# A change to a kernel

A Trainium2 kernel in Tile. Each change is traced through the code before it is run; then its result is given, and at the end why.

## The inputs

From the reference program:

~~~python
kernel_name = 'mk_perceiver_d4_seqx_r4_ac1f24'
~~~

The reference program's inputs, by name, type and shape:

~~~text
x: float32 [16, 64, 256]
ctx_768: float32 [16, 1024, 192]
mask_BxS2_bk0: bool [16, 1024]
L0_xattn_Wq: float32 [256, 256]
L0_xattn_Wk: float32 [256, 192]
L0_xattn_Wv: float32 [256, 192]
L0_xattn_Wo: float32 [256, 256]
L0_attn_ln_w: float32 [256]
L0_attn_ln_b: float32 [256]
L0_attn_in_proj_w: float32 [1288, 256]
L0_attn_conv_w: float32 [768, 4]
L0_attn_conv_b: float32 [768]
L0_attn_dt_bias: float32 [8]
L0_attn_A_log: float32 [8]
L0_attn_D: float32 [8]
L0_attn_norm_w: float32 [512]
L0_attn_out_proj_w: float32 [256, 512]
L0_ffn_gate_w: float32 [8, 256]
L0_ffn_up_w: float32 [8, 256, 256]
L0_ffn_up_b: float32 [8, 256]
L0_ffn_down_w: float32 [8, 256, 256]
L0_ffn_down_b: float32 [8, 256]
L0_ffn_sh_up_w: float32 [256, 256]
L0_ffn_sh_up_b: float32 [256]
L0_ffn_sh_down_w: float32 [256, 256]
L0_ffn_sh_down_b: float32 [256]
L1_xattn_Wq: float32 [256, 512]
L1_xattn_Wk: float32 [192, 512]
L1_xattn_Wv: float32 [192, 512]
L1_xattn_Wo: float32 [512, 256]
L1_xattn_bo: float32 [256]
L1_attn_norm_w: float32 [256]
L1_attn_in_proj_w: float32 [1024, 256]
L1_attn_in_proj_b: float32 [1024]
L1_attn_conv_w: float32 [512, 512, 4]
L1_attn_conv_b: float32 [512]
L1_attn_out_proj_w: float32 [256, 512]
L1_attn_out_proj_b: float32 [256]
L1_attn_A_log: float32 [512, 16]
L1_attn_D_param: float32 [512]
L1_attn_dt: float32 [512]
L1_attn_B_param: float32 [512, 16]
L1_attn_C_param: float32 [512, 16]
L1_ffn_gate_w: float32 [8, 256]
L1_ffn_w1: float32 [8, 256, 1024]
L1_ffn_b1: float32 [8, 1024]
L1_ffn_w2: float32 [8, 1024, 256]
L1_ffn_b2: float32 [8, 256]
L2_xattn_Wq: float32 [256, 512]
L2_xattn_Wk: float32 [192, 512]
L2_xattn_Wv: float32 [192, 512]
L2_xattn_Wo: float32 [512, 256]
L2_xattn_bo: float32 [256]
L2_attn_in_proj_w: float32 [1024, 256]
L2_attn_conv_w: float32 [512, 1, 4]
L2_attn_conv_b: float32 [512]
L2_attn_x_proj_w: float32 [48, 512]
L2_attn_dt_proj_w: float32 [512, 16]
L2_attn_dt_proj_b: float32 [512]
L2_attn_A_log: float32 [512, 16]
L2_attn_D: float32 [512]
L2_attn_norm_w: float32 [512]
L2_attn_out_proj_w: float32 [256, 512]
L2_ffn_gate_w: float32 [8, 256]
L2_ffn_correction_bias: float32 [8]
L2_ffn_Wg: float32 [8, 256, 128]
L2_ffn_Wu: float32 [8, 256, 128]
L2_ffn_Wd: float32 [8, 128, 256]
L2_ffn_Wg_s: float32 [256, 128]
L2_ffn_Wu_s: float32 [256, 128]
L2_ffn_Wd_s: float32 [128, 256]
L3_xattn_ln_x_g: float32 [192]
L3_xattn_ln_x_b: float32 [192]
L3_xattn_ln_l_g: float32 [256]
L3_xattn_ln_l_b: float32 [256]
L3_xattn_qn_g: float32 [64]
L3_xattn_kn_g: float32 [64]
L3_xattn_Wq: float32 [256, 256]
L3_xattn_Wkv: float32 [512, 192]
L3_xattn_Wlkv: float32 [512, 256]
L3_xattn_Wo: float32 [256, 256]
L3_xattn_bo: float32 [256]
L3_attn_Wq: float32 [256, 256]
L3_attn_Wk: float32 [256, 256]
L3_attn_Wv: float32 [256, 256]
L3_attn_Wo: float32 [256, 256]
L3_ffn_wg: float32 [256, 8]
L3_ffn_w1: float32 [8, 256, 1024]
L3_ffn_b1: float32 [8, 1024]
L3_ffn_w2: float32 [8, 1024, 256]
L3_ffn_b2: float32 [8, 256]
~~~

## The kernel

This version passes the check below. Parts that the changes do not touch are left out, as marked.

~~~python
from contextlib import ExitStack
import concourse.bass as bass
import concourse.tile as tile
from concourse import bass_utils, mybir
from concourse._compat import with_exitstack
from concourse.masks import make_identity
F32 = mybir.dt.float32
U8 = mybir.dt.uint8
AF = mybir.ActivationFunctionType
ALU = mybir.AluOpType
AX = mybir.AxisListType
PSUM = bass.MemoryType.PSUM
P = 128
B, TQ, D = 16, 64, 256
N = B * TQ
NT = N // P
S, C = 1024, 192
C1 = C - P
NKC = S // P
class Table:
    def __init__(self, *entries):
        self.at, self.n = {}, 0
# ... lines 23 to 41 left out
def bc(ap, axis, n):
    ap = ap.unsqueeze(axis)
    shape = list(ap.shape)
    shape[axis] = n
    return ap.to_broadcast(shape)
class Queue:
    def __init__(self, then, engine):
        self.then, self.engine = then, engine
# ... lines 50 to 55 left out
class Net:
    def __init__(self, ctx, tc, a):
# ... lines 58 to 61 left out
        self.resid = ctx.enter_context(tc.tile_pool(name="resid", bufs=1))
        self.wpool = ctx.enter_context(tc.tile_pool(name="w", bufs=5))
        self.small = ctx.enter_context(tc.tile_pool(name="small", bufs=2))
# ... lines 65 to 79 left out
        self.xnT = self.resid.tile([P, 2, N], F32, name="xnT")
# ... lines 81 to 115 left out
    def add_row(self, name, pool):
        lo, hi = ROWS.at[name]
        row = pool.tile([P, D], F32, name="row")
        self.nc.scalar.dma_start(out=row, in_=self.a["prow"][:, lo:hi].to_broadcast([P, D]))
        order = mybir.DependencyInfo(mybir.DependencyClass.NoSync, mybir.DependencyReason.DATA)
        for t in range(NT):
            ins = self.nc.gpsimd.tensor_tensor(self.X[:, t, :], self.X[:, t, :], row, ALU.add)
            self.tc.add_manual_dep(ins.ins, self.last_root.ins.name, order, reason="after the norm")
# ... lines 124 to 130 left out
    def in_order(self, ins, engine="pe"):
# ... lines 132 to 140 left out
    def mm(self, out, lhsT, rhs, start=True, stop=True):
        self.in_order(self.nc.tensor.matmul(out, lhsT=lhsT, rhs=rhs, start=start, stop=stop))
    def tr(self, out, in_):
        self.in_order(self.nc.tensor.transpose(out, in_, self.ident))
    def copy(self, i, out, in_):
        if i % 2 == 0:
            self.nc.vector.tensor_copy(out, in_)
        else:
            self.nc.scalar.copy(out, in_)
# ... lines 150 to 155 left out
    def layernorm(self, dst, src, eps=1e-5, twice=None, then=None):
        nc = self.nc
        st = self.small.tile([P, NT, 6], F32, tag="st", name="st")
# ... lines 159 to 203 left out
    def ctx_sigma(self, b, cx):
        nc = self.nc
        st = self.small.tile([P, NKC, 6], F32, tag="st", name="st")
# ... lines 207 to 214 left out
        nc.vector.tensor_reduce(nm, ps, AX.X, ALU.max, negate=True)
        nc.scalar.activation(out, ps, AF.Exp, bias=nm, accum_out=sm)
        nc.vector.reciprocal(sm, sm)
        nc.vector.tensor_scalar(out, out, sm, None, ALU.mult)
    def transpose_keys(self, dst, pr, pool):
        for jh in range(2):
            pt = pool.tile([P, 512], F32, tag="t", name="pst")
# ... lines 222 to 225 left out
    def xattn_direct(self, L):
        nc, tc, a = self.nc, self.tc, self.a
        dve, act = self.queue("dve", nc.vector), self.queue("act", nc.scalar)
        H = 16
        wq = self.w(a[f"{L}_Wq"].rearrange("(k p) n -> p k n", p=P), [P, 2, D], "wq")
        wk = self.w(a[f"{L}_Wk"].rearrange("(k p) n -> p k n", p=P), [P, 2, D], "wk")
        wv = self.w(a[f"{L}_Wv"].rearrange("(k p) n -> p k n", p=P), [P, 2, D], "wv")
        wo = self.w(a[f"{L}_Wo"].rearrange("(k p) n -> p k n", p=P), [P, 4, D], "wo")
        with ExitStack() as es:
            one = es.enter_context(tc.tile_pool(name=f"{L}one", bufs=1))
            two = es.enter_context(tc.tile_pool(name=f"{L}two", bufs=2))
            thr = es.enter_context(tc.tile_pool(name=f"{L}thr", bufs=3))
            ps_s = es.enter_context(tc.tile_pool(name=f"{L}ps_s", bufs=2, space=PSUM))
            ps_t = es.enter_context(tc.tile_pool(name=f"{L}ps_t", bufs=3, space=PSUM))
            ps_o = es.enter_context(tc.tile_pool(name=f"{L}ps_o", bufs=1, space=PSUM))
            own = one.tile([P, 2], F32, name="own")
# ... lines 242 to 245 left out
            vs = []
# ... lines 247 to 251 left out
            qb = one.tile([P, 2, B, 2, TQ], F32, name="qb")
            for g in range(2):
                for m in range(2):
# ... lines 255 to 259 left out
                    src = ps.rearrange("p (b q) -> p b q", q=TQ)
# ... lines 261 to 265 left out
            def project(b, piece):
# ... lines 267 to 271 left out
                if piece < 2:
# ... lines 273 to 275 left out
                    for n in range(2):
                        rows = slice(n * 64, (n + 1) * 64)
# ... lines 278 to 281 left out
                else:
# ... lines 283 to 288 left out
                    for i in range(2):
                        for n in range(2):
                            rows, jj = slice(n * 64, (n + 1) * 64), 2 * jh + i
# ... lines 292 to 303 left out
            def scores(b, c):
                pss = [ps_s.tile([P, S], F32, tag="s", name="pss") for _ in range(2)]
                m = c // 2
                for n in range(2):
                    cols = slice(n * 512, (n + 1) * 512)
                    for e in range(2):
                        r = ((2 * c + e) % 4) * 32
                        ql = qb[r : r + 32, m, b].rearrange("p h q -> p (h q)")
# ... lines 312 to 317 left out
            def exps(ps, nm):
                pr = thr.tile([P, S], F32, tag="pr", name="pr", bufs=4)
                sm = self.small.tile([P, 1], F32, tag="sm", name="sm", bufs=4)
                act.activation(pr, ps, AF.Exp, bias=nm, accum_out=sm)
                return pr, sm
# ... lines 323 to 325 left out
            def transposes(dst, pr):
                for jh, copy in enumerate((dve.tensor_copy, act.copy)):
                    pt = ps_t.tile([P, 512], F32, tag="t", name="pst")
# ... lines 329 to 357 left out
            pss = scores(0, 0)
# ... lines 359 to 362 left out
            for i, (b, c) in enumerate(steps):
# ... lines 364 to 366 left out
                if ahead:
                    pss = scores(*ahead)
                    nms[0] = least(pss[0])
                pT = thr.tile([P, NKC, 2, P], F32, tag="pT", name="pT")
# ... lines 371 to 394 left out
    def xattn_folded(self, L):
        nc, tc, a = self.nc, self.tc, self.a
        H, DK = 8, 64
        wq = self.w(a[f"{L}_Wq"].rearrange("(k p) n -> p k n", p=P), [P, 2, 512], "wq")
        wkT = self.w(a[f"{L}_WkT"].rearrange("(k p) n -> p k n", p=P), [P, 4, 2 * P], "wkT")
        wv = self.w(a[f"{L}_Wv"].rearrange("(k p) n -> p k n", p=P), [P, 2, 512], "wv")
# ... lines 401 to 403 left out
        with ExitStack() as es:
            one = es.enter_context(tc.tile_pool(name=f"{L}one", bufs=1))
            two = es.enter_context(tc.tile_pool(name=f"{L}two", bufs=2))
            thr = es.enter_context(tc.tile_pool(name=f"{L}thr", bufs=3))
            ps_s = es.enter_context(tc.tile_pool(name=f"{L}ps_s", bufs=2, space=PSUM))
            ps_t = es.enter_context(tc.tile_pool(name=f"{L}ps_t", bufs=2, space=PSUM))
# ... lines 410 to 413 left out
            def queries(g, m):
                tok = slice(g * T, (g + 1) * T)
                qT = qTs[m] = two.tile([P, T], F32, tag="qT", name="qT")
                ps = ps_t.tile([P, T], F32, tag="t", name="psq")
                for k in range(2):
                    self.mm(ps, wq[:, k, m * P : (m + 1) * P], self.xnT[:, k, tok], k == 0, k == 1)
                nc.scalar.mul(qT, ps, float(DK**-0.5))
            def fold(g, m):
# ... lines 422 to 424 left out
                pss = [ps_s.tile([P, 1024], F32, tag="s", name="psqw") for _ in range(2)]
# ... lines 426 to 448 left out
                pTs[b] = two.tile([P, NKC, 512], F32, tag="pT", name="pT")
            def scores(b, r):
# ... lines 451 to 455 left out
                ql = [qw[:, i, b % G, 2 * r : 2 * r + 2, :].rearrange("p h q -> p (h q)") for i in range(2)]
# ... lines 457 to 459 left out
                for n in range(2):
                    cols, rows = slice(n * 512, (n + 1) * 512), slice(n * 64, (n + 1) * 64)
                    self.mm(ps[:, cols], ql[1][rows], c1[rows, :], False, True)
                pr = thr.tile([P, S], F32, tag="pr", name="pr")
                self.softmax(pr, ps)
                return pr
            def values(b, r):
# ... lines 467 to 471 left out
                for j in (2 * r, 2 * r + 1):
                    rows = slice((j % 2) * 64, (j % 2 + 1) * 64)
# ... lines 474 to 505 left out
            pr = scores(0, 0)
            for i, (b, r) in enumerate(steps):
# ... lines 508 to 532 left out
                pr = nxt
# ... lines 534 to 538 left out
    def mamba2(self):
# ... lines 540 to 542 left out
        HD, NH, T = 64, 8, TQ
# ... lines 544 to 549 left out
        with ExitStack() as es:
# ... lines 551 to 555 left out
            upto, after = (one.tile([P, T], F32, name=n) for n in ("upto", "after"))
# ... lines 557 to 585 left out
            pss, accs = {}, {}
# ... lines 587 to 602 left out
            def taps(c):
                src = pss[c].rearrange("p (b t) -> p b t", t=T)
# ... lines 605 to 694 left out
            tile_ps = es.enter_context(tc.tile_pool(name=f"{L}ps", bufs=1, space=PSUM))
# ... lines 696 to 698 left out
            def scores(t):
                tok = slice(t * P, (t + 1) * P)
# ... lines 701 to 728 left out
            def transposed(t):
                pt = tile_ps.tile([P, 512], F32, tag="t", name="pt")
# ... lines 731 to 793 left out
    def mamba_conv(self):
# ... lines 795 to 802 left out
        with ExitStack() as es:
# ... lines 804 to 808 left out
            row = one.tile([P, D], F32, name="row")
# ... lines 810 to 878 left out
            def toeplitz(i, more):
                T = two.tile([P, TB, TQ], F32, tag="T", name="T", bufs=4)
# ... lines 881 to 927 left out
    def mamba1(self):
# ... lines 929 to 931 left out
        NS, G, TK, LAG = 16, 2, 512, 3
        NG = NS // G
# ... lines 934 to 937 left out
        with ExitStack() as es:
# ... lines 939 to 956 left out
            pss, accs = {}, {}
# ... lines 958 to 971 left out
            def taps(c):
                src = pss[c].rearrange("p (b t) -> p b t", t=TQ)
# ... lines 974 to 1008 left out
            for c in range(4):
# ... lines 1010 to 1012 left out
                ):
                    tc.add_manual_dep(ins.ins, self.last_root.ins.name, order, reason="after the norm")
            for dA in dAs:
                ins = nc.gpsimd.memset(dA, 0.0)
                tc.add_manual_dep(ins.ins, self.last_root.ins.name, order, reason="after the norm")
# ... lines 1018 to 1056 left out
            def decays(i):
                hf, g, c = units[i]
                src = dls[c][:, hf * TK : (hf + 1) * TK].rearrange("p (b s) -> p b s", s=TQ)[:, :, 1:]
# ... lines 1060 to 1091 left out
            for c in range(4):
# ... lines 1093 to 1095 left out
                for hf in range(2):
                    pt = mid.tile([P, 512], F32, tag="m", name="ptd")
# ... lines 1098 to 1109 left out
            thr = es.enter_context(tc.tile_pool(name=f"{L}thr", bufs=3))
# ... lines 1111 to 1134 left out
            def add(i, n):
                hf, g, c = units[i]
                tok = slice(hf * TK, (hf + 1) * TK)
# ... lines 1138 to 1145 left out
            def roots(hf):
                pf = ps_f.tile([P, 512], F32, tag="f", name="pf")
                for t in range(4):
                    tok = slice((4 * hf + t) * P, (4 * hf + t + 1) * P)
# ... lines 1150 to 1193 left out
    def xattn3(self):
# ... lines 1195 to 1197 left out
        H, KT = 4, NKC + 1
        KEYS = KT * P
# ... lines 1200 to 1203 left out
        with ExitStack() as es:
# ... lines 1205 to 1208 left out
            ps_s = es.enter_context(tc.tile_pool(name=f"{L}ps_s", bufs=1, space=PSUM))
            d_off = dram.tile([B, KEYS], F32, name="d_off")
            mask8 = two.tile([B, S], U8, tag="pr", name="mask8")
            nc.scalar.dma_start(out=mask8, in_=a["mask"])
            off = two.tile([B, S], F32, tag="pr", name="off")
# ... lines 1214 to 1243 left out
            qb = one.tile([P, 2, B, 2, TQ], F32, name="qb")
# ... lines 1245 to 1247 left out
            same = one.tile([P, P], F32, name="same")
            nc.gpsimd.memset(same, 0.0)
            for h in range(2):
                r = slice(h * 64, (h + 1) * 64)
# ... lines 1252 to 1254 left out
            for i in range(2):
                for lst, nm in ((kks, "kk"), (vvs, "vv")):
                    x = one.tile([P, KT, H, 64], F32, name=f"{nm}{i}")
                    nc.gpsimd.memset(x[64 - 64 * i : 128 - 64 * i, NKC], 0.0)
                    lst.append(x)
            ctxs, offs, kvl, st, late = {}, {}, {}, {}, []
            def square(x, n):
                sq = two.tile([P, 2 * H, 64], F32, tag="sq", name="sq")
                act.activation(sq[:, : n * H].rearrange("p (j h) d -> p j h d", j=n), x, AF.Square)
                return x, n, sq
            def roots(x, n, sq):
                rn = self.small.tile([P, 2 * H], F32, tag="rnk", name="rnk", bufs=6)
                r = rn[:, : n * H]
                dve.tensor_reduce(r, sq[:, : n * H], AX.X, ALU.add)
                nc.gpsimd.tensor_scalar(r, r, 1.0 / 64, 1e-16, ALU.mult, ALU.max)
                nc.gpsimd.tensor_tensor(r, r, self.mhalf[:, : n * H], ALU.pow)
                late.append((x, r.rearrange("p (j h) -> p j h", j=n)))
            def scale():
                x, r = late.pop(0)
                dve.tensor_tensor(x, x, bc(r, 3, 64), ALU.mult)
# ... lines 1275 to 1278 left out
            def latents(b):
                own = slice(b % 2 * 64, b % 2 * 64 + 64)
                if b % 2 == 0:
                    pl = mid.tile([P, 512], F32, tag="m", name="pkl")
                    for k in range(2):
                        self.mm(pl, self.xnT[:, k, b * TQ : b * TQ + P], wl[:, k, :], k == 0, k == 1)
                    kvl[0] = two.tile([P, 512], F32, tag="kvl", name="kvl")
                    act.copy(kvl[0], pl)
                for i, dst in enumerate((kks[b % 2], vvs[b % 2])):
                    nc.gpsimd.tensor_copy(
                        dst[own, NKC].rearrange("p h d -> p (h d)"), kvl[0][own, i * D : (i + 1) * D]
                    )
                return kks[b % 2][:, NKC : NKC + 1]
            def project(b, j):
# ... lines 1293 to 1298 left out
                for n in range(2):
                    r = slice(n * 64, (n + 1) * 64)
# ... lines 1301 to 1315 left out
            def keys_T(b):
                kk = kks[b % 2]
                st["kT"] = kT = one.tile([P, 2, KEYS], F32, tag="kT", name="kT")
                pts = [[mid.tile([P, 512], F32, tag="m", name="ptk") for _ in range(2)] for _ in range(2)]
                last = mid.tile([P, 512], F32, tag="m", name="ptl")
                def move(c, j):
                    pt, at = (last, c) if j == NKC else (pts[c][j // 4], j % 4)
                    self.tr(
                        pt[:, at * P : (at + 1) * P], kk[:, j, 2 * c : 2 * c + 2, :].rearrange("p h d -> p (h d)")
# ... lines 1325 to 1330 left out
                act.copy(kT[:, :, S:], last[:, : 2 * P].rearrange("p (c k) -> p c k", c=2))
                for c in range(2):
                    for j in (3, 7):
                        move(c, j)
                        j0 = j // 4 * 4
                        act.copy(kT[:, c, j0 * P : (j0 + 4) * P], pts[c][j // 4])
            def scores(b, c):
                if c == 0:
                    st["sums"] = self.small.tile([P, 2], F32, tag="sums", name="sums")
                ps = ps_s.tile([P, 3 * 512], F32, tag="s", name="pss")
                ql = qb[:, c, b].rearrange("p h q -> p (h q)")
                for n0 in range(0, KEYS, 512):
                    cols = slice(n0, min(n0 + 512, KEYS))
                    self.mm(ps[:, cols], ql, st["kT"][:, c, cols])
                pr = two.tile([P, KEYS], F32, tag="pr", name="pr")
                nm = self.small.tile([P, 1], F32, tag="nm", name="nm", bufs=4)
                dve.tensor_tensor_reduce(pr, ps[:, :KEYS], offs[b], 1.0, 3e38, ALU.add, ALU.min, nm)
                act.activation(pr, pr, AF.Exp, bias=nm, scale=-1.0, accum_out=st["sums"][:, c : c + 1])
                return pr
            def probs_T(c, pr):
                pT = two.tile([P, KT, P], F32, tag="pT", name="pT")
                for j0 in range(0, KT, 4):
                    pt = mid.tile([P, 512], F32, tag="m", name="ptp")
                    m = min(4, KT - j0)
                    for j in range(m):
                        self.tr(pt[:, j * P : (j + 1) * P], pr[:, (j0 + j) * P : (j0 + j + 1) * P])
                    src = pt[:, : m * P].rearrange("p (j q) -> p j q", q=P)
                    if c == 1 and j0 == 4:
                        dve.tensor_copy(pT[:, j0 : j0 + m], src)
                    else:
                        act.copy(pT[:, j0 : j0 + m], src)
                return pT
            def values(b, c, pT):
                if c == 0:
                    st["po"] = mid.tile([P, 512], F32, tag="m", name="po")
                for j in range(KT):
                    for h in range(2):
                        self.mm(
                            st["po"][h * 64 : (h + 1) * 64, c * TQ : (c + 1) * TQ],
                            vvs[b % 2][:, j, 2 * c + h, :],
                            pT[:, j, h * TQ : (h + 1) * TQ],
# ... lines 1372 to 1374 left out
            def diag():
                ri = self.small.tile([P, 2], F32, tag="ri2", name="ri2")
                dve.reciprocal(ri, st["sums"])
                rd = two.tile([P, 2, TQ], F32, tag="rd", name="rd")
                nc.gpsimd.tensor_tensor(rd, bc(eye2, 1, 2), bc(ri, 2, TQ), ALU.mult)
                return rd
            def spread(rd):
# ... lines 1382 to 1384 left out
                act.copy(rb, pb[:, :P].rearrange("p (c q) -> p c q", c=2))
# ... lines 1386 to 1395 left out
            q = self.xn.rearrange("p t (h d) -> p t h d", h=H)
            for i in range(4):
                ps = mid.tile([P, 512], F32, tag="m", name="psq")
                for t in range(2):
                    tt = 2 * i + t
                    for k in range(2):
                        self.mm(
                            ps[:, t * D : (t + 1) * D], self.xnT[:, k, tt * P : (tt + 1) * P], wq[:, k, :], k == 0, k == 1
                        )
                act.copy(q[:, 2 * i : 2 * i + 2], ps.rearrange("p (t h d) -> p t h d", t=2, h=H))
# ... lines 1406 to 1408 left out
            for i in range(4):
                scale()
                pt = mid.tile([P, 512], F32, tag="m", name="ptq")
                for c in range(2):
                    for t in range(2):
                        self.tr(
                            pt[:, (2 * c + t) * P : (2 * c + t + 1) * P],
                            q[:, 2 * i + t, 2 * c : 2 * c + 2, :].rearrange("p h d -> p (h d)"),
                        )
                src = pt.rearrange("p (c b q) -> p c b q", c=2, b=4)
                bs = slice(4 * i, 4 * i + 4)
                dve.tensor_scalar(qb[:64, :, bs, 0, :], src[:64], gain[:64], None, ALU.mult)
                act.mul(qb[64:, :, bs, 1, :], src[64:], gain[64:])
            scale()
            self.add_row(f"{L}_bo", one)
            for b in range(B):
# ... lines 1425 to 1456 left out
                dve.tensor_tensor(
                    oT[:, :, b * TQ : (b + 1) * TQ], st["po"][:, :P].rearrange("p (c q) -> p c q", c=2), rb, ALU.mult
                )
                if more:
                    scale()
            self.set_order(False)
            self.out_proj(oT, wo, mid)
    def attn3(self):
        nc, tc, a = self.nc, self.tc, self.a
        dve, act = self.queue("dve", nc.vector), self.queue("act", nc.scalar)
        L = "L3_attn"
        H, HD = 16, 16
        wqk = self.wpool.tile([P, 2, 2, D], F32, tag="w", name="wqk")
        for i, n in enumerate(("Wq", "Wk")):
            nc.gpsimd.dma_start(out=wqk[:, :, i, :], in_=a[f"{L}_{n}"].rearrange("(k p) n -> p k n", p=P))
        wv = self.w(a[f"{L}_Wv"].rearrange("(k p) n -> p k n", p=P), [P, 2, D], "wv")
        wo = self.w(a[f"{L}_Wo"].rearrange("(k p) n -> p k n", p=P), [P, 2, D], "wo")
        with ExitStack() as es:
            one = es.enter_context(tc.tile_pool(name=f"{L}one", bufs=1))
            two = es.enter_context(tc.tile_pool(name=f"{L}two", bufs=2))
            mid = es.enter_context(tc.tile_pool(name=f"{L}mid", bufs=6, space=PSUM))
            ps_s = es.enter_context(tc.tile_pool(name=f"{L}ps_s", bufs=1, space=PSUM))
            own = one.tile([P, 4], F32, name="own")
            nc.gpsimd.memset(own, 0.0)
            for h in range(4):
                nc.gpsimd.memset(own[32 * h : 32 * h + 32, h : h + 1], 1.0 / HD)
            augs, vs = [], []
            for i in range(2):
                aug = one.tile([P, 2 * H, 32], F32, name=f"aug{i}")
                nc.gpsimd.memset(aug, 0.0)
                augs.append(aug)
            for i in range(4):
                v = one.tile([P, H, HD + 1], F32, name=f"v{i}")
                nc.gpsimd.memset(v, 1.0)
                vs.append(v)
            w4 = wqk.rearrange("p k i (h d) -> p (k i h) d", d=HD)
            wm = one.tile([P, 4 * H], F32, name="wm")
            nc.vector.tensor_reduce(wm, w4, AX.X, ALU.add)
            nc.vector.tensor_scalar(wm, wm, 1.0 / HD, None, ALU.mult)
            nc.vector.tensor_tensor(w4, w4, bc(wm, 2, HD), ALU.subtract)
            self.norm_T(mid, "m")
            self.set_order(True)
            st = [{} for _ in range(NT)]
            def project(t):
                tok = slice(t * P, (t + 1) * P)
                ps = mid.tile([P, 512], F32, tag="m", name="pqk")
                for k in range(2):
                    self.mm(ps, self.xnT[:, k, tok], wqk[:, k], k == 0, k == 1)
                pv = mid.tile([P, 512], F32, tag="m", name="pv")
                for k in range(2):
                    self.mm(pv[:, :D], self.xnT[:, k, tok], wv[:, k, :], k == 0, k == 1)
                st[t]["p"] = ps, pv
            def keep(t):
                ps, pv = st[t].pop("p")
                ps3 = ps.rearrange("p (h d) -> p h d", d=HD)
                aug = augs[t % 2]
                sq = two.tile([P, 2 * H, HD], F32, tag="sq", name="sq")
                act.activation(sq, ps3, AF.Square, scale=float((HD - 1) ** -0.5))
                act.copy(aug[:, :, :HD], ps3)
                act.copy(vs[t % 4][:, :, :HD], pv[:, :D].rearrange("p (h d) -> p h d", d=HD))
                dve.tensor_reduce(aug[:, :, HD], sq, AX.X, ALU.add)
            def channels(t):
                pts = []
                for i in range(2):
                    pt = mid.tile([P, 4, P], F32, tag="m", name="pt")
                    for c in range(4):
                        h = i * H + 4 * c
                        self.tr(pt[:, c, :], augs[t % 2][:, h : h + 4, :].rearrange("p h d -> p (h d)"))
                    pts.append(pt)
                st[t]["t"] = pts
            def keys(t):
                st[t]["ka"] = two.tile([P, 4, P], F32, tag="ka", name="ka")
                act.copy(st[t]["ka"], st[t]["t"][1])
            def queries(t):
                qb = st[t]["qb"] = two.tile([P, 4, 2, 4, TQ], F32, tag="qb", name="qb")
                src = st[t].pop("t")[0].rearrange("p c (b q) -> p c b q", q=TQ)
                for h in range(2):
                    act.mul(qb[:, :, :, h, :], src, own[:, h : h + 1])
                for h in range(2, 4):
                    dve.tensor_scalar(qb[:, :, :, h, :], src, own[:, h : h + 1], None, ALU.mult)
            def scores(t):
                qb, ka = st[t].pop("qb"), st[t].pop("ka")
                ps = ps_s.tile([P, 8, 2, TQ], F32, tag="s", name="pss")
# ... lines 1540 to 1547 stand in the diff
                dve.tensor_tensor(pr, ps, bc(mx, 3, TQ), ALU.subtract)
            def exps(t):
                act.activation(st[t]["pr"], st[t]["pr"], AF.Exp)
            def probs_T(t):
                pr = st[t].pop("pr")
                pT = st[t]["pT"] = two.tile([P, 8, 2, TQ], F32, tag="pT", name="pT")
                for i, copy in enumerate((act.copy, dve.tensor_copy)):
                    pt = mid.tile([P, 4, 2, TQ], F32, tag="m", name="ptp")
                    for g in range(4):
                        self.tr(
                            pt[:, g].rearrange("p h q -> p (h q)"), pr[:, 4 * i + g].rearrange("p b k -> p (b k)")
                        )
                    copy(pT[:, 4 * i : 4 * i + 4], pt)
            def values(t):
                pT, v = st[t].pop("pT"), vs[t % 4]
                o = mid.tile([P, 512], F32, tag="m", name="o")
                o3 = o[:, : H * (HD + 1)].rearrange("p (h d) -> p h d", h=H)
                for h in range(H):
                    for b in range(2):
                        r = slice(b * 64, (b + 1) * 64)
                        self.mm(o3[r, h, :], pT[r, h // 2, h % 2, :], v[r, h, :])
                ri = two.tile([P, H], F32, tag="ri", name="ri")
                dve.reciprocal(ri, o3[:, :, HD])
                on = st[t]["on"] = two.tile([P, H, HD], F32, tag="on", name="on")
                dve.tensor_tensor(on, o3[:, :, :HD], bc(ri, 2, HD), ALU.mult)
            def values_T(t):
                on = st[t].pop("on").rearrange("p h d -> p (h d)")
                pt = mid.tile([P, 512], F32, tag="m", name="pto")
                for c in range(2):
                    self.tr(pt[:, c * P : (c + 1) * P], on[:, c * P : (c + 1) * P])
                st[t]["po"] = pt
            def keep_T(t):
                oT = st[t]["oT"] = two.tile([P, 2, P], F32, tag="oT", name="oT")
                dve.tensor_copy(oT, st[t].pop("po")[:, : 2 * P].rearrange("p (c q) -> p c q", c=2))
            def output(t):
                oT = st[t].pop("oT")
                py = mid.tile([P, 512], F32, tag="m", name="py")
                for c in range(2):
                    self.mm(py[:, :D], oT[:, c, :], wo[:, c, :], c == 0, c == 1)
                dve.tensor_tensor(self.X[:, t, :], self.X[:, t, :], py[:, :D], ALU.add)
            project(0)
            keep(0)
            project(1)
            channels(0)
            keys(0)
            queries(0)
            keep(1)
            for i in range(NT + 1):
                now, after, last = i < NT, i + 1 < NT, i > 0
                if now:
                    scores(i)
                if last:
                    values(i - 1)
                if after:
                    channels(i + 1)
                    keys(i + 1)
                if now:
                    exps(i)
                if last:
                    values_T(i - 1)
                if i + 2 < NT:
                    project(i + 2)
                if after:
                    queries(i + 1)
                if last:
                    keep_T(i - 1)
                if now:
                    probs_T(i)
                if last:
                    output(i - 1)
                if i + 2 < NT:
                    keep(i + 2)
            self.set_order(False)
    def gate_logits(self, wg, pool, tag, dst):
        ps = pool.tile([P, 512], F32, tag=tag, name="pgate")
        for t in range(NT):
            for k in range(2):
                self.mm(ps[:, t * 8 : (t + 1) * 8], self.xnT[:, k, t * P : (t + 1) * P], wg[:, k, :], k == 0, k == 1)
        self.nc.vector.tensor_copy(dst, ps[:, : NT * 8].rearrange("p (t e) -> p t e", e=8))
    def softmax8(self, s):
        nc = self.nc
        m = self.small.tile([P, NT], F32, tag="g1", name="g1")
        nc.vector.tensor_reduce(m, s, AX.X, ALU.max)
        nc.vector.tensor_tensor(s, s, bc(m, 2, 8), ALU.subtract)
        nc.scalar.activation(s, s, AF.Exp)
        self.over_sum(s, s, 0.0)
    def over_sum(self, out, s, eps):
# ... lines 1635 to 1640 left out
        nc.vector.tensor_tensor(out, s, bc(m, 2, s.shape[2]), ALU.mult)
    def ranks(self, dst, s, n, pool):
# ... lines 1643 to 1645 left out
        other, own = bc(s, 2, n), bc(s, 3, n)
        nc.vector.tensor_tensor(gt, other, own, ALU.is_gt)
        nc.vector.tensor_tensor(eq, other, own, ALU.is_equal)
        nc.vector.tensor_tensor(eq, eq, bc(self.lt8[:, :n, :n], 1, NT), ALU.mult)
        nc.vector.tensor_tensor(gt, gt, eq, ALU.add)
        nc.vector.tensor_reduce(dst, gt, AX.X, ALU.add)
    def add_down_bias(self, comb, i, big, mid, pool, more=None):
# ... lines 1653 to 1659 left out
        for t in range(NT):
            tok = slice(t * P, (t + 1) * P)
            ps = mid.tile([P, 512], F32, tag="m", name="pb")
            self.mm(ps[:, :D], cT[:, tok], self.downb[:, i, :], True, more is None)
            if more is not None:
                more(ps[:, :D], tok)
            nc.vector.tensor_tensor(self.X[:, t, :], self.X[:, t, :], ps[:, :D], ALU.add)
    def experts(self, comb, hidden, act, w_up, w_down, b_up, big, mid, two):
        nc = self.nc
        HC = hidden // P
        for e in range(8):
            wu, wd = w_up(e), w_down(e)
            hT = two.tile([P, HC, N], F32, tag="hT", name="hT")
            for c in range(HC):
                ps = big.tile([P, N], F32, tag="b", name="pu")
                for n in range(2):
                    for k in range(2):
                        self.mm(
                            ps[:, n * 512 : (n + 1) * 512],
                            wu[:, k, c * P : (c + 1) * P],
                            self.xnT[:, k, n * 512 : (n + 1) * 512],
# ... lines 1681 to 1691 left out
    def moe_pools(self, es, L):
        tc = self.tc
        return (
            es.enter_context(tc.tile_pool(name=f"{L}one", bufs=1)),
            es.enter_context(tc.tile_pool(name=f"{L}two", bufs=2)),
            es.enter_context(tc.tile_pool(name=f"{L}big", bufs=2, space=PSUM)),
            es.enter_context(tc.tile_pool(name=f"{L}mid", bufs=4, space=PSUM)),
        )
    def choices(self, r, one, mid):
# ... lines 1701 to 1705 left out
        on = one.tile([P, 8, J], F32, name="on")
# ... lines 1707 to 1714 left out
        nc.vector.tensor_tensor(prev, upto, oh, ALU.subtract)
# ... lines 1716 to 1719 left out
    def slots(self, place, oh, s, one, mid, NG, keep):
# ... lines 1721 to 1729 left out
        if keep:
            nc.vector.tensor_reduce(t1, oh.rearrange("p e j -> p j e"), AX.X, ALU.add)
            nc.vector.tensor_scalar(t1, t1, 1.0, -65536.0, ALU.subtract, ALU.mult)
            nc.vector.tensor_tensor(sl, sl, t1, ALU.add)
        at = one.tile([P, J, NG + 1], F32, name="at")
        inb = one.tile([P, J, P], F32, name="inb")
        val = one.tile([P, J, 2, NG], F32, name="val")
        nc.vector.tensor_tensor(at, bc(sl, 2, NG + 1), bc(self.nth[:, : NG + 1], 1, J), ALU.is_ge)
        nc.vector.tensor_reduce(low, at[:, :, 1:], AX.X, ALU.add)
        nc.vector.scalar_tensor_tensor(low, low, -float(P), sl, ALU.mult, ALU.add)
        for h in range(4):
            js = slice(h * J // 4, (h + 1) * J // 4)
            nc.vector.tensor_tensor(inb[:, js], bc(low[:, js], 2, P), bc(lane, 1, J // 4), ALU.is_equal)
        nc.vector.tensor_tensor(at[:, :, :NG], at[:, :, :NG], at[:, :, 1:], ALU.subtract)
        nc.vector.tensor_tensor(val[:, :, 0], at[:, :, :NG], bc(self.token, 2, NG), ALU.mult)
        prod = one.tile([P, 8, J], F32, name="prod")
        for k in range(2):
            ks = slice(k * NT, (k + 1) * NT)
            nc.vector.tensor_tensor(prod[:, :, ks], oh[:, :, ks], s.rearrange("p t e -> p e t"), ALU.mult)
        nc.vector.tensor_reduce(gate, prod.rearrange("p e j -> p j e"), AX.X, ALU.add)
        nc.vector.tensor_tensor(val[:, :, 1], at[:, :, :NG], bc(gate, 2, NG), ALU.mult)
# ... lines 1751 to 1753 left out
        row, weight, none, second = (one.tile([P, NG], F32, name=f"row{i}") for i in range(4))
        src, to = (one.tile([P, NG], I32, name=f"at{i}") for i in range(2))
# ... lines 1756 to 1758 left out
        nc.vector.tensor_scalar(src, second, 0.0, None, ALU.max)
# ... lines 1760 to 1762 left out
        return src, to, weight
    def take(self, src, g, n, d_x, pool):
        xg = pool.tile([P, n, D], F32, tag="xg", name="xg", bufs=3)
        for i in range(n):
            self.nc.gpsimd.indirect_dma_start(
# ... lines 1768 to 1770 left out
                in_offset=bass.IndirectOffsetOnAxis(ap=src[:, g + i : g + i + 1], axis=0),
            )
        return xg
    def expert(self, xg, n, wu, wd, bias, act, weight, to, g, d_y, sent, big, mid, two):
        nc = self.nc
        W, HC = n * P, 8
        pt = mid.tile([P, 2, W], F32, tag="m", name="pxg")
        for i in range(n):
            for k in range(2):
                nc.tensor.transpose(pt[:, k, i * P : (i + 1) * P], xg[:, i, k * P : (k + 1) * P], self.ident)
        xT = two.tile([P, 2, W], F32, tag="xT", name="xT")
        nc.vector.tensor_copy(xT, pt)
        hT = two.tile([P, HC, W], F32, tag="hT", name="hT")
        per = N // W
# ... lines 1785 to 1809 left out
    def add_sent(self, d_y, sent, pool):
        nc = self.nc
        sync = mybir.DependencyInfo(mybir.DependencyClass.Sync, mybir.DependencyReason.DATA)
        for t in range(NT):
# ... lines 1814 to 1817 left out
            for other in sent:
                self.tc.add_manual_dep(ins.ins, other, sync, reason="sent rows")
# ... lines 1820 to 1822 left out
    def rows_dram(self, es, L):
        dram = es.enter_context(self.tc.tile_pool(name=f"{L}rows", bufs=1, space=bass.MemoryType.DRAM))
        return dram.tile([N, D], F32, name=f"{L}x"), dram.tile([2 * N, D], F32, name=f"{L}y")
    def ffn0(self):
# ... lines 1827 to 1831 left out
        with ExitStack() as es:
# ... lines 1833 to 1842 left out
            for c in range(2):
                ps = big.tile([P, N], F32, tag="b", name="pus")
                for n in range(2):
                    for k in range(2):
                        self.mm(
                            ps[:, n * 512 : (n + 1) * 512],
                            su[:, k, c * P : (c + 1) * P],
                            self.xnT[:, k, n * 512 : (n + 1) * 512],
# ... lines 1851 to 1854 left out
            def shared(ps, tok):
                for c in range(2):
                    self.mm(ps, hT[:, c, tok], sd[:, c, :], False, c == 1)
# ... lines 1858 to 1869 left out
    def ffn1(self):
        nc, a = self.nc, self.a
        L = "L1_ffn"
        NG = 2 * N // P + 7
        I32 = mybir.dt.int32
        wg = self.w(a[f"{L}_gate_wT"].rearrange("(k p) n -> p k n", p=P), [P, 2, 8], "wg")
        with ExitStack() as es:
# ... lines 1877 to 1892 left out
            nc.vector.tensor_tensor(over, bc(self.nth[:, : 2 * NT], 1, 8), bc(pn[:, :8], 2, 2 * NT), ALU.is_lt)
            nc.vector.tensor_reduce(fill, over, AX.X, ALU.add)
            nc.vector.tensor_scalar(fill, fill, float(P), None, ALU.mult)
            nc.vector.tensor_tensor(below, self.lt8, bc(fill, 1, 8), ALU.mult)
            nc.vector.tensor_reduce(base, below, AX.X, ALU.add)
            place = one.tile([P, 8, 2 * NT], F32, name="place")
            nc.vector.scalar_tensor_tensor(place, pq, -1.0, bc(base, 2, 2 * NT), ALU.add, ALU.add)
# ... lines 1900 to 1902 left out
            of = one.tile([P, NG], F32, name="of")
            whose = one.tile([P, NG], I32, name="whose")
            nc.vector.tensor_tensor(fill, fill, base, ALU.add)
            nc.vector.tensor_tensor(done, bc(fill, 1, NG), bc(self.nth[:, :NG], 2, 8), ALU.is_le)
# ... lines 1907 to 1909 left out
            src, to, weight = self.slots(place, oh, s, one, mid, NG, False)
            self.add_down_bias(s, 1, big, mid, one)
            sent = []
            for g in range(NG):
                up = two.tile([P, 2048 + 8], F32, tag="up", name="up", bufs=3)
                down = two.tile([P, 8, D], F32, tag="down", name="down", bufs=3)
                for t, name in ((up, "up"), (down.rearrange("p c d -> p (c d)"), "down")):
# ... lines 1917 to 1922 left out
                    if t is up:
                        xg = self.take(src, g, 1, d_x, two)
# ... lines 1925 to 1927 left out
    def ffn2(self):
        nc, a = self.nc, self.a
        L = "L2_ffn"
        NG, I = 4, P
        wg = self.w(a[f"{L}_gate_wT"].rearrange("(k p) n -> p k n", p=P), [P, 2, 8], "wg")
        with ExitStack() as es:
# ... lines 1934 to 1942 left out
            nc.vector.tensor_tensor(sc, s, bc(self.bcast(f"{L}_correction_bias"), 1, NT), ALU.add)
# ... lines 1944 to 1947 left out
            nc.vector.tensor_tensor(pair, pair, bc(gr, 3, 2), ALU.mult)
# ... lines 1949 to 1952 left out
            for e in range(-1, 8):
                src = [a[f"{L}_{k}_s"] if e < 0 else a[f"{L}_{k}"][e] for k in ("Wg", "Wu", "Wd")]
                wgu = self.wpool.tile([P, 2, 2, I], F32, tag="w", name="wgu")
                for i in range(2):
                    nc.gpsimd.dma_start(out=wgu[:, i], in_=src[i].rearrange("(k p) n -> p k n", p=P))
                wd = self.w(src[2], [I, D], "wd")
                pg, pu = (big.tile([P, N], F32, tag="b", name=n) for n in ("pg", "pu"))
                for i, ps in enumerate((pg, pu)):
                    for n in range(2):
                        cols = slice(n * 512, (n + 1) * 512)
                        for k in range(2):
                            self.mm(ps[:, cols], wgu[:, i, k, :], self.xnT[:, k, cols], k == 0, k == 1)
# ... lines 1965 to 1975 left out
    def ffn3(self):
# ... lines 1977 to 1980 left out
        with ExitStack() as es:
# ... lines 1982 to 1985 left out
            nc.scalar.dma_start(out=d_y.rearrange("(i p) d -> p i d", p=P), in_=bc(zero, 1, 2 * NT))
# ... lines 1987 to 1998 left out
            nc.vector.tensor_tensor(place, pq, bc(base, 2, 2 * NT), ALU.add)
# ... lines 2000 to 2002 left out
            src, to, weight = self.slots(place, oh, s, one, mid, 16, True)
# ... lines 2004 to 2008 left out
            for e in range(8):
                wu = self.w(a[f"{L}_w1"][e].rearrange("(k p) n -> p k n", p=P), [P, 2, 1024], "wu")
                wd = self.w(a[f"{L}_w2"][e].rearrange("(k p) n -> p k n", p=P), [P, 8, D], "wd")
                xg = self.take(src, 2 * e, 2, d_x, two)
# ... lines 2013 to 2015 left out
def layouts(i):
    import numpy as np
    def pad_heads(w):
        out = np.zeros((16, 32, w.shape[1]), w.dtype)
        out[:, :16] = w.reshape(16, 16, -1)
        return out.reshape(512, -1)
    d = {}
    d["x"] = i["x"].reshape(N, D)
# ... lines 2024 to 2027 left out
    d["ctxP"] = i["ctx_768"].reshape(B, NKC, P, C).transpose(0, 2, 1, 3)
# ... lines 2029 to 2047 left out
        d[f"{L}_{k}_wT"] = i[f"{L}_{k}_w"].T
    d["L0_ffn_gate_wT"] = i["L0_ffn_gate_w"].T
    for k in ("up_w", "down_w", "sh_up_w", "sh_down_w"):
        d[f"L0_ffn_{k}"] = i[f"L0_ffn_{k}"]
    d["L1_ffn_gate_wT"] = i["L1_ffn_gate_w"].T
    def by_expert(w):
        return w.reshape(8, -1, P, w.shape[-1]).transpose(0, 2, 1, 3).reshape(8 * P, -1)
    d["L1_ffn_up"] = np.concatenate([by_expert(i["L1_ffn_w1"]), by_expert(i["L1_ffn_b1"].reshape(8, -1, 1))], 1)
    d["L1_ffn_down"] = by_expert(i["L1_ffn_w2"])
    d["L2_ffn_gate_wT"] = i["L2_ffn_gate_w"].T
    for k in ("Wg", "Wu", "Wd", "Wg_s", "Wu_s", "Wd_s"):
        d[f"L2_ffn_{k}"] = i[f"L2_ffn_{k}"]
    d["L3_xattn_WkvT"] = twice(i["L3_xattn_Wkv"].T)
    for k in ("Wq", "Wlkv", "Wo"):
        d[f"L3_xattn_{k}T"] = i[f"L3_xattn_{k}"].T
    d["mask"] = i["mask_BxS2_bk0"]
    for k in ("Wq", "Wk", "Wv"):
        d[f"L3_attn_{k}"] = i[f"L3_attn_{k}"]
    d["L3_attn_Wo"] = i["L3_attn_Wo"]
    for k in ("wg", "w1", "w2"):
        d[f"L3_ffn_{k}"] = i[f"L3_ffn_{k}"]
    shared = np.stack([i["L0_ffn_sh_down_b"], np.zeros(D, np.float32), np.zeros(D, np.float32)])[None]
    d["downb"] = np.concatenate([np.stack([i["L0_ffn_down_b"], i["L1_ffn_b2"], i["L3_ffn_b2"]], 1), shared])
    def column(name):
        v = i[name]
        if name in ("L3_xattn_qn_g", "L3_xattn_kn_g"):
            v = np.concatenate([v, v])
        if name.startswith("L3_xattn_ln_x"):
            v = np.concatenate([v, v[P:]])
        if name.endswith("conv_w"):
            v = v.reshape(-1, 4)
        if name in ("L0_ffn_up_b", "L3_ffn_b1"):
            v = v.reshape(-1)
        v = v.reshape(v.shape[0] // P, P, -1)
        return v.transpose(1, 0, 2).reshape(P, -1)
    d["pcol"] = np.concatenate([column(n) for n in COLS.at], 1)
# ... lines 2084 to 2121 left out
def kernel(**inputs):
# ... lines 2123 to 2126 left out
    return r.results[0]["out"].reshape(B, TQ, D)
~~~

## The check

Each version is built for the chip and then run in the instruction-level simulator with its race detector on. The run must end, and the outputs must be finite and agree with the reference within bounds. A version can fail by a data race, a semaphore race, a deadlock, NaN or inf, wrong values, a read of memory that it has not written, or a refusal by the build. The simulator fills memory that was never written with NaN and refuses most reads of bytes that still belong to an earlier tile. Tile gives a tile its slot at its first write; tiles of one tag take their slots in the order in which the code first writes them, while other ready work may be reordered; a deadlock over slots is found when the kernel is built.

## Change 1, to the kernel above

~~~diff
--- before.py
+++ after.py
@@ -1540,8 +1540,9 @@
                 for g in range(8):
                     c, h = divmod(2 * g, 4)
                     for b in range(2):
-                        ql = qb[:, c, b, h : h + 2, :].rearrange("p h q -> p (h q)")
-                        self.mm(ps[:, g, b, :], ql, ka[:, c, b * TQ : (b + 1) * TQ])
+                        for hh in range(2):
+                            r = slice(64 * hh, 64 * hh + 64)
+                            self.mm(ps[r, g, b, :], qb[:, c, b, h + hh, :], ka[:, c, b * TQ : (b + 1) * TQ])
                 pr = st[t]["pr"] = two.tile([P, 8, 2, TQ], F32, tag="pr", name="pr")
                 mx = two.tile([P, 8, 2], F32, tag="mx", name="mx")
                 dve.tensor_reduce(mx, ps, AX.X, ALU.max)
~~~

### Trace

1. One hunk, in `scores` of `attn3`. The single matmul per `(g, b)`, with a 128-column stationary `ql` over heads `h, h+1`, becomes two matmuls, `hh` = 0 and 1. Each takes the stationary `qb[:, c, b, h + hh, :]` and writes `ps[r, g, b, :]` with `r = slice(64 * hh, 64 * hh + 64)`. It touches `qb` (tag "qb"), `ka` (tag "ka") and the PSUM tile `ps` (pool `ps_s`, tag "s"). No tile, tag or pool is added.

2. Old mapping. `qb` is `[P, 4, 2, 4, TQ]`, indexed (p, c, b, h, q). `ql` flattened `(h q)` into 128 columns, column hh·64+q being head `h+hh`, query q. A matmul computes `lhsT.T @ rhs`, so that column became output partition hh·64+q. The new code sends head `h+hh`, query q to partition 64·hh+q, the same place.

3. Loop by hand. g=0: c,h = divmod(0,4) = (0,0), heads 0 and 1. g=1: (0,2), heads 2 and 3. g=4: (2,0). g=7: divmod(14,4) = (3,2), heads 2 and 3. The largest `h + hh` is 3 and the largest c is 3, both inside dims of size 4. The moving operand `ka[:, c, b * TQ : (b + 1) * TQ]` is `[128, 64]` and is unchanged. Each output element is the same 128-term contraction as before.

4. Are the operand shapes legal? The stationary is `[128, 64]`, K=128 and M=64, contiguous along q, in SBUF from partition 0. The output is 64 partitions × 64 fp32 from partition 0 or 64. The Trainium skill, "TensorE: Matmul & The Clock Gate", states that the tile position is taken from the operands' start partitions at 0/32/64/96, the column tile being the output's start partition. The row position is 0 for both, and the column positions 0 and 64 are in that list.

5. Banks. `ps` is `[P, 8, 2, TQ]` fp32: 1024 values, 4096 bytes, two banks. The offset of `ps[:, g, b, :]` is (g·128 + b·64)·4 bytes: g=0,b=0 at 0; g=3,b=1 at 1792..2048, the end of bank 0; g=4,b=0 at 2048; g=7,b=1 at 3840..4096. Each write is 256 bytes and lies in one bank.

6. Do the two matmuls of a pair collide in one bank? hh=0 writes quadrants 0 and 1 and hh=1 writes quadrants 2 and 3, at the same columns. The Trainium skill, "PSUM — Partial Sum Buffer", says different column tiles may use one bank at once on disjoint partitions, and that the hazard is between different row tiles. All 32 matmuls here contract over partitions 0..127, so they form one row tile. The 64-row tiles in `values` write `o` from pool `mid`, a separate PSUM tile.

7. Written bits. `mm` is called without flags, so `start=True, stop=True` holds for every matmul. Each clears the bits of its bank on its two quadrants and overwrites its own 64 columns. The same PSUM page states that only bits are cleared and the data stays. No matmul into `ps` runs with `start=False`, so no partial sum depends on a cleared bit.

8. Coverage before the read. `dve.tensor_reduce(mx, ps, AX.X, ALU.max)` and `dve.tensor_tensor(pr, ps, bc(mx, 3, TQ), ALU.subtract)` read all 128 partitions × 1024 columns. The writes number 8·2·2 = 32 blocks of 64 × 64, which is 131072 elements = 128 × 1024, all disjoint. No byte of the previous trip's tile is left to read.

9. Writers of the stationary. `queries(t)` fills `qb[:, :, :, h, :]` for h=0,1 with `act.mul` and h=2,3 with `dve.tensor_scalar`. `queries(0)` precedes the loop, and `queries(i + 1)` precedes `scores(i + 1)`. At g=0 both matmuls read ACT-written heads, and at g=1 both read DVE-written heads. Tile tracks these reads by access and emits the waits.

10. Ordering and slots. `ps_s` has `bufs=1`. The first write on trip t (g=0, b=0, hh=0) takes the slot after the DVE subtract of trip t−1 releases it, and that subtract depends only on earlier PE work and `mx`. The added matmuls sit consecutively where the old ones stood, between `output(i - 2)` of the previous trip and `values(i - 1)`, and touch no other tag, so the chain gains no backward edge. The body of `in_order` is left out.

11. Forecast. No fault was found in mapping, bounds, coverage, banks or slots. The riskiest new access is the hh=1 write to partitions 64..127 of a bank the hh=0 matmul has just written. It is closed by `r = slice(64 * hh, 64 * hh + 64)`, which keeps the quadrants disjoint, together with the default `start=True`. The version should pass.

Verdict before the run: it passes the check (chance of passing: 93 in 100).

### Result

The version passed the check. It also gave the right result on a Trainium2 chip.

## Why change 1 passed

A near version failed with a data race:

~~~text
PsumBankConflict: PSUM bank conflict (core 0): PE WRITE(pss_21271) and the earlier PE WRITE(pss_21271) both use PSUM bank 6, partitions 0-31, and nothing orders them: the earlier instruction is PE instruction #10858 and engine PE is only synchronized with PE instructions through #10857. PSUM collision: two Tensor Engine matmuls from different row tiles (stationary operands at SBUF partitions 0 and 32, tiling mode 32x64) write the same PSUM bank quadrant (partitions 0-63 and 0-63) without ordering. The PE array runs different row tiles of one tiling mode concurrently; on trn2 this is NRT error 1004 (PSUM_COLLISION) at 4 or more fp32 columns per matmul and silently wrong sums at 1-2 columns.
[cut]
~~~

From that version to this one (the hunks that bear on the fault; 7 others are left out):

~~~diff
--- before.py
+++ after.py
@@ -1477,4 +1477,8 @@
             mid = es.enter_context(tc.tile_pool(name=f"{L}mid", bufs=6, space=PSUM))
             ps_s = es.enter_context(tc.tile_pool(name=f"{L}ps_s", bufs=1, space=PSUM))
+            own = one.tile([P, 4], F32, name="own")
+            nc.gpsimd.memset(own, 0.0)
+            for h in range(4):
+                nc.gpsimd.memset(own[32 * h : 32 * h + 32, h : h + 1], 1.0 / HD)
             augs, vs = [], []
             for i in range(2):
@@ -1528,32 +1526,37 @@
                 st[t]["t"] = pts
             def keys(t):
-                pts = st[t].pop("t")
-                ka = st[t]["ka"] = two.tile([P, 4, P], F32, tag="ka", name="ka")
-                qa = st[t]["qa"] = two.tile([P, 4, P], F32, tag="qa", name="qa")
-                act.copy(ka, pts[1])
-                act.mul(qa, pts[0], 1.0 / HD)
+                st[t]["ka"] = two.tile([P, 4, P], F32, tag="ka", name="ka")
+                act.copy(st[t]["ka"], st[t]["t"][1])
+            def queries(t):
+                qb = st[t]["qb"] = two.tile([P, 4, 2, 4, TQ], F32, tag="qb", name="qb")
+                src = st[t].pop("t")[0].rearrange("p c (b q) -> p c b q", q=TQ)
+                for h in range(2):
+                    act.mul(qb[:, :, :, h, :], src, own[:, h : h + 1])
+                for h in range(2, 4):
+                    dve.tensor_scalar(qb[:, :, :, h, :], src, own[:, h : h + 1], None, ALU.mult)
             def scores(t):
-                qa, ka = st[t].pop("qa"), st[t].pop("ka")
-                ps = ps_s.tile([P, H, TQ], F32, tag="s", name="pss")
-                for h in range(H):
-                    c, j = divmod(h, 4)
-                    rows = slice(32 * j, 32 * j + 32)
+                qb, ka = st[t].pop("qb"), st[t].pop("ka")
+                ps = ps_s.tile([P, 8, 2, TQ], F32, tag="s", name="pss")
+                for g in range(8):
+                    c, h = divmod(2 * g, 4)
                     for b in range(2):
-                        r = slice(b * 64, (b + 1) * 64)
-                        self.mm(ps[r, h, :], qa[rows, c, r], ka[rows, c, r])
-                pr = st[t]["pr"] = two.tile([P, H, TQ], F32, tag="pr", name="pr")
-                mx = two.tile([P, H], F32, tag="mx", name="mx")
+                        for hh in range(2):
+                            r = slice(64 * hh, 64 * hh + 64)
+                            self.mm(ps[r, g, b, :], qb[:, c, b, h + hh, :], ka[:, c, b * TQ : (b + 1) * TQ])
+                pr = st[t]["pr"] = two.tile([P, 8, 2, TQ], F32, tag="pr", name="pr")
+                mx = two.tile([P, 8, 2], F32, tag="mx", name="mx")
                 dve.tensor_reduce(mx, ps, AX.X, ALU.max)
-                dve.tensor_tensor(pr, ps, bc(mx, 2, TQ), ALU.subtract)
+                dve.tensor_tensor(pr, ps, bc(mx, 3, TQ), ALU.subtract)
             def exps(t):
                 act.activation(st[t]["pr"], st[t]["pr"], AF.Exp)
             def probs_T(t):
                 pr = st[t].pop("pr")
-                pT = st[t]["pT"] = two.tile([P, 8, P], F32, tag="pT", name="pT")
+                pT = st[t]["pT"] = two.tile([P, 8, 2, TQ], F32, tag="pT", name="pT")
                 for i, copy in enumerate((act.copy, dve.tensor_copy)):
-                    pt = mid.tile([P, 4, P], F32, tag="m", name="ptp")
+                    pt = mid.tile([P, 4, 2, TQ], F32, tag="m", name="ptp")
                     for g in range(4):
-                        h = 2 * (4 * i + g)
-                        self.tr(pt[:, g], pr[:, h : h + 2, :].rearrange("p h k -> p (h k)"))
+                        self.tr(
+                            pt[:, g].rearrange("p h q -> p (h q)"), pr[:, 4 * i + g].rearrange("p b k -> p (b k)")
+                        )
                     copy(pT[:, 4 * i : 4 * i + 4], pt)
             def values(t):
~~~

The risk lay in `scores`, where 16 matmuls now write each bank of `pss`, eight per partition half. The rule comes from the Trainium skill, "PSUM — Partial Sum Buffer": different column tiles may share a bank on disjoint partitions, while unordered writes from different row tiles of one tiling mode into one bank × quadrant collide. The message states the same row-tile rule.

The near version ran `self.mm(ps[r, h, :], qa[rows, c, r], ka[rows, c, r])` with `rows = slice(32 * j, 32 * j + 32)`. Its stationary is 32×64, the tiling mode the message names. Each head takes 256 bytes, so heads 0 to 7 share a bank. The pair is likely h=0 and h=1 at b=0: stationaries at partitions 0 and 32, both writing partitions 0-63.

Here `qb[:, c, b, h + hh, :]` and `ka[:, c, b * TQ : (b + 1) * TQ]` span partitions 0..127, so all 32 matmuls use one row tile. Heads are selected by data instead: `own` is zero outside rows `32 * h : 32 * h + 32`, and `queries` multiplies by it. The split only moves the column tile between 0 and 64 and gives head `h + hh` the partitions that `(h q)` gave it. Every matmul has `start=True`, so no accumulation depends on cleared bits.

The trace in hindsight. Step 6 decided it: all 32 matmuls contract over partitions 0..127, one row tile. Step 11 credited disjoint quadrants, which covers only matmuls of different `hh`; the eight matmuls sharing a bank and half are protected by the row tile.

Step 10 is false in "depends only on earlier PE work and `mx`". The subtract is the first write to `pr`, so it also needs one of two "pr" slots, freed after `exps` and `probs_T` two tiles back. Both are issued earlier, so no cycle forms.

Step 10 rested on the left-out `in_order`; the build found no deadlock. The chip run supports step 4's column tile at 64.

To carry over. When a matmul into a shared PSUM bank is split, check whether the pieces differ in the output's start partition or in the operands' start partition. The first is column tiling and may share a bank on disjoint partitions; the second is row tiling, and unordered writes from different row tiles of one tiling mode to one bank × quadrant collide even at disjoint columns.
